# A change to a kernel

A Trainium2 kernel in Tile. Each change is traced through the code before it is run; then its result is given, and at the end why.

## The inputs

The reference program's inputs, by name, type and shape:

~~~text
L0_attn_x: float32 [2, 1024, 512]
L0_attn_wq: float32 [512, 512]
L0_attn_bq: float32 [512]
L0_attn_wk: float32 [512, 512]
L0_attn_bk: float32 [512]
L0_attn_wv: float32 [512, 512]
L0_attn_bv: float32 [512]
L0_attn_wo: float32 [512, 512]
L0_attn_bo: float32 [512]
L0_ffn_W_router: float32 [512, 8]
L0_ffn_W_gate: float32 [512, 1376]
L0_ffn_W_up: float32 [512, 1376]
L0_ffn_W_down: float32 [1376, 512]
L0_ffn_sA_gate: float32 [512, 8]
L0_ffn_sB_gate: float32 [8, 1376]
L0_ffn_sA_up: float32 [512, 8]
L0_ffn_sB_up: float32 [8, 1376]
L0_ffn_sA_down: float32 [1376, 8]
L0_ffn_sB_down: float32 [8, 512]
L0_ffn_A_gate: float32 [8, 512, 8]
L0_ffn_B_gate: float32 [8, 8, 1376]
L0_ffn_A_up: float32 [8, 512, 8]
L0_ffn_B_up: float32 [8, 8, 1376]
L0_ffn_A_down: float32 [8, 1376, 8]
L0_ffn_B_down: float32 [8, 8, 512]
L0_ffn_expert_bias: float32 [8]
~~~

## The kernel

This version passes the check below.

~~~python
from contextlib import ExitStack
import concourse.bass as bass
import concourse.tile as tile
from concourse import mybir
from concourse.bass import ts
from concourse.masks import make_identity
from concourse._compat import with_exitstack
F32 = mybir.dt.float32
AF = mybir.ActivationFunctionType
ALU = mybir.AluOpType
AX = mybir.AxisListType
P = 128
N_HEADS = 16
TOP_K = 2
LN_EPS = 1e-5
DIV_EPS = 1e-8
@with_exitstack
def layer_kernel(
    ctx: ExitStack,
    tc: tile.TileContext,
    x: bass.AP,
    wqT: bass.AP,
    wkT: bass.AP,
    wvT: bass.AP,
    woT: bass.AP,
    bq: bass.AP,
    bk: bass.AP,
    bv: bass.AP,
    w_router: bass.AP,
    ebias: bass.AP,
    w_gate: bass.AP,
    w_up: bass.AP,
    w_down: bass.AP,
    a_gate: bass.AP,
    b_gate: bass.AP,
    a_up: bass.AP,
    b_up: bass.AP,
    a_down: bass.AP,
    b_down: bass.AP,
    out: bass.AP,
):
    nc = tc.nc
    PSUM = bass.MemoryType.PSUM
    DRAM = bass.MemoryType.DRAM
    EN = mybir.EngineType
    ctx.enter_context(tc.manual_schedule(engines={EN.PE, EN.DVE, EN.Activation, EN.Pool}))
    NT, D = x.shape
    DFF = w_gate.shape[1]
    E = w_router.shape[1]
    LR = a_gate.shape[1]
    RANK = LR // (E + 1)
    ER = E * RANK
    SCALE = 1.0 / RANK
    DK = D // N_HEADS
    HPC = P // DK
    NC = D // P
    NTILE = NT // P
    TB = 512
    TPB = TB // P
    NBATCH = 2
    TPBATCH = NTILE // NBATCH
    BT = NT // NBATCH
    FULL = DFF // P
    NP = FULL // 2
    REST = DFF - FULL * P
    RC = slice(FULL * P, DFF)
    SG = P // 32
    HD = D // 2
    UT = TB // 2
    NQ = UT // P
    NPQ = NC // 2
    def by_chunk(w):
        return w.rearrange("(c p) n -> p c n", p=P)
    def pool(stack, name, bufs=1, **k):
        return stack.enter_context(tc.tile_pool(name=name, bufs=bufs, reuse_waits="tile", **k))
    const = pool(ctx, "const")
    dram = ctx.enter_context(tc.tile_pool(name="dram", bufs=1, space=DRAM))
    slots = pool(ctx, "slots")
    def slot(k, shape, name):
        return slots.tile([P, *shape], F32, tag=f"s{k}", name=name)
    h_dram = [[dram.tile([2, P, 4, UT], F32, name=f"h_dram{b}_{j}") for j in range(NP)] for b in range(NBATCH)]
    r_dram = [dram.tile([2, REST, 2, UT], F32, name=f"r_dram{b}") for b in range(NBATCH)]
    q_dram = [[dram.tile([2, P, 4, UT], F32, name=f"q_dram{b}_{j}") for j in range(NPQ)] for b in range(NBATCH)]
    kvo_dram = [dram.tile([P, NC, D], F32, name=f"kvo_dram{b}") for b in range(NBATCH)]
    ffn_stack = ExitStack()
    ffn = pool(ffn_stack, "ffn")
    xnT = [[slot(2 * b + i, [2, BT], f"xnT{b}_{i}") for i in range(2)] for b in range(NBATCH)]
    def xt(b, c, cols):
        return xnT[b][c // 2][:, c % 2, cols]
    p2_stack = ExitStack()
    p2 = pool(p2_stack, "p2")
    p2w = pool(p2_stack, "p2w", bufs=2)
    p1_stack = ExitStack()
    p1 = pool(p1_stack, "p1", side="right")
    p1w = pool(p1_stack, "p1w", bufs=2, side="right")
    ident = const.tile([P, P], F32, name="ident")
    make_identity(nc, ident)
    x_sb = {}
    x_ring = slot(9, [4, D], "x_ring")
    def load_x(i):
        x_sb[i] = x_ring[:, i % 4, :]
        nc.sync.dma_start(out=x_sb[i], in_=x[ts(i, P), :])
    wk_sb = p1.tile([P, NC, D + E], F32, name="wk_sb")
    load_x(0)
    load_x(1)
    nc.scalar.dma_start(out=wk_sb[:, :, D:], in_=by_chunk(w_router))
    bk_sb = p1.tile([P, D], F32, name="bk_sb")
    nc.scalar.dma_start(out=bk_sb, in_=bk.partition_broadcast(P))
    for c in range(NC):
        nc.sync.dma_start(out=wk_sb[:, c, 0:D], in_=wkT[ts(c, P), :])
    load_x(2)
    load_x(3)
    a_in = p1.tile([P, NC, 2, LR], F32, name="a_in")
    for i, a in enumerate((a_gate, a_up)):
        nc.sync.dma_start(out=a_in[:, :, i, :], in_=by_chunk(a))
    ad_sb = const.tile([P, FULL + 1, LR], F32, name="ad_sb")
    nc.sync.dma_start(out=ad_sb[:, 0:FULL, :], in_=by_chunk(a_down[0 : FULL * P, :]))
    nc.sync.dma_start(out=ad_sb[0:REST, FULL, :], in_=a_down[RC, :])
    eb_sb = p2.tile([P, E], F32, name="eb_sb")
    nc.sync.dma_start(out=eb_sb, in_=ebias.partition_broadcast(P))
    bv_sb = p1.tile([P, NC], F32, name="bv_sb")
    with nc.allow_non_contiguous_dma("one column for each chunk"):
        nc.sync.dma_start(out=bv_sb, in_=bv.rearrange("(c p) -> p c", p=P))
    bq_sb = p2.tile([P, NC], F32, name="bq_sb")
    nc.sync.dma_start(out=bq_sb, in_=bq)
    n_sa = 2 * NC + FULL + 1
    n_sat = (n_sa + SG - 1) // SG
    sat = const.tile([P, n_sat, P], F32, name="sat")
    sa = p2.tile([P, n_sat * SG, 32], F32, name="sa")
    ones = p1.tile([P, P], F32, name="ones")
    nc.gpsimd.memset(ones, 1.0)
    ksd = []
    for b in range(NBATCH):
        t = p2.tile([P, 2, NC, 32], F32, name=f"ksd{b}")
        nc.gpsimd.memset(t, 0.0)
        ksd.append(t)
    nc.gpsimd.memset(sa, 0.0)
    agu_sb = p2.tile([P, NC, 2 * ER], F32, name="agu_sb")
    def gather_factors():
        for i in range(2):
            nc.gpsimd.tensor_copy(sa[:, i * NC : (i + 1) * NC, 0:RANK], a_in[:, :, i, ER:LR])
            nc.gpsimd.tensor_copy(agu_sb[:, :, i * ER : (i + 1) * ER], a_in[:, :, i, 0:ER])
        nc.gpsimd.tensor_copy(sa[:, 2 * NC : 2 * NC + FULL, 0:RANK], ad_sb[:, 0:FULL, ER:LR])
        nc.gpsimd.tensor_copy(sa[0:REST, 2 * NC + FULL, 0:RANK], ad_sb[0:REST, FULL, ER:LR])
    before = p2.tile([P, E, E], F32, name="before")
    nc.gpsimd.memset(before, 0.0)
    for e in range(1, E):
        nc.gpsimd.memset(before[:, e, 0:e], 1.0)
    spread = p2.tile([P, 2, P], F32, name="spread")
    def make_spread():
        for c in range(SG):
            rows = slice(c * 32, (c + 1) * 32)
            for g in range(2):
                nc.gpsimd.tensor_copy(
                    spread[rows, g, :].rearrange("p (h k) -> p h k", k=DK),
                    ident[rows, :]
                    .rearrange("p (c h j) -> p c h j", h=HPC, j=32 // HPC)[:, c, :, 4 * g : 4 * g + 1]
                    .to_broadcast([32, HPC, DK]),
                )
    mv = p1.tile([P, NTILE, nc.vector.BN_AGGR_DIM], F32, name="mv")
    rstd = p1.tile([P, NTILE], F32, name="rstd")
    wT = [const.tile([P, BT], F32, name=f"wT{b}") for b in range(NBATCH)]
    psum1 = ExitStack()
    ps_kv_pool = pool(psum1, "ps_kv", space=PSUM)
    ps_pool = [pool(psum1, "ps1", bufs=4, space=PSUM)]
    def bank(name, shape=None):
        return ps_pool[0].tile(shape or [P, TB], F32, tag="ps", name=name)
    def stats(first, n):
        for i in range(first, first + n):
            st = p1w.tile([P, nc.vector.BN_STATS_DIM], F32, tag="st", name=f"st{i}")
            nc.vector.bn_stats(out=st, in_=x_sb[i])
            nc.vector.bn_aggr(out=mv[:, i, :], in_=st)
        sl = slice(first, first + n)
        ve = p1w.tile([P, TPB], F32, tag="ve", name=f"ve{first}")[:, 0:n]
        nc.vector.tensor_scalar_add(ve, mv[:, sl, 1], LN_EPS)
        sd = p1w.tile([P, TPB], F32, tag="sd", name=f"sd{first}")[:, 0:n]
        nc.scalar.activation(sd, ve, AF.Sqrt)
        r0 = p1w.tile([P, TPB], F32, tag="r0", name=f"r0{first}")[:, 0:n]
        nc.vector.reciprocal(r0, sd)
        nt = p1w.tile([P, TPB], F32, tag="nt", name=f"nt{first}")[:, 0:n]
        nc.vector.tensor_mul(nt, r0, r0)
        nc.vector.tensor_mul(nt, nt, ve)
        nc.vector.tensor_scalar(nt, nt, -0.5, 1.5, ALU.mult, ALU.add)
        nc.vector.tensor_mul(rstd[:, sl], r0, nt)
    xns = {}
    def norm(i):
        xns[i] = p1w.tile([P, D], F32, tag="xn", name=f"xn{i}", bufs=4)
        nc.vector.tensor_scalar(
            xns[i], x_sb[i], mv[:, i, 0:1], rstd[:, i : i + 1], ALU.subtract, ALU.mult
        )
    def transpose_x(i):
        pt = bank(f"pt{i}", [P, NC, P])
        for c in range(NC):
            nc.tensor.transpose(pt[:, c, :], xns[i][:, ts(c, P)], ident)
        for k in range(2):
            nc.scalar.copy(xnT[i // TPBATCH][k][:, :, ts(i % TPBATCH, P)], pt[:, 2 * k : 2 * k + 2, :])
    lg = {}
    def project_k(i):
        cols = ts(i % TPBATCH, P)
        pk = [bank(f"pk{i}_{s}", [P, HD + s * E]) for s in range(2)]
        for c in range(NC):
            for s in range(2):
                nc.tensor.matmul(
                    pk[s], xt(i // TPBATCH, c, cols), wk_sb[:, c, s * HD : (s + 1) * HD + s * E],
                    start=(c == 0), stop=(c == NC - 1),
                )
        g, t = i // TPB, i % TPB
        if t == 0:
            lg[g] = p2.tile([P, TPB, E], F32, tag="lg", name=f"lg{g}", bufs=2)
        nc.scalar.copy(lg[g][:, t, :], pk[1][:, HD:])
        kt = p1w.tile([P, D], F32, tag="kt", name=f"kt{i}")
        for s in range(2):
            nc.vector.tensor_add(kt[:, ts(s, HD)], pk[s][:, 0:HD], bk_sb[:, ts(s, HD)])
        ek = p1w.tile([P, D], F32, tag="ek", name=f"ek{i}")
        nc.vector.tensor_scalar_min(ek, kt, 0.0)
        nc.scalar.activation(ek, ek, AF.Exp)
        return kt, ek
    def elu_k(kt, ek):
        nc.vector.scalar_tensor_tensor(kt, kt, 0.0, ek, ALU.max, ALU.add)
    def accumulate(i, pg, ksum, xn, kt):
        j = i % TPBATCH
        if j == 0:
            nc.gpsimd.tensor_copy(ksum, kt)
        else:
            nc.gpsimd.tensor_add(ksum, ksum, kt)
        for m in range(NC):
            nc.tensor.matmul(pg[m], xn[:, ts(m, P)], kt, start=(j == 0), stop=(j == TPBATCH - 1))
    class Finish:
        def __init__(self, b, pg, ksum):
            self.b, self.pg, self.ksum = b, pg, ksum
        def copies(self):
            self.gt = slot(7, [NC, D], f"gt{self.b}")
            for m in range(NC):
                nc.scalar.copy(self.gt[:, m, :], self.pg[m])
        def sums(self):
            pr = bank(f"pr{self.b}")
            nc.tensor.matmul(pr, ones, self.ksum, start=True, stop=True)
            self.ksr = p1.tile([P, D], F32, tag="ksr", name=f"ksr{self.b}")
            nc.scalar.copy(self.ksr, pr)
            pc = bank(f"pc{self.b}", [P, NC])
            for c in range(NC):
                nc.tensor.matmul(pc[:, c : c + 1], self.ksum[:, ts(c, P)], ones[:, 0:1], start=True, stop=True)
            for h in range(HPC):
                rows = slice(h * DK, (h + 1) * DK)
                for g in range(2):
                    nc.vector.tensor_copy(
                        ksd[self.b][rows, g, :, 8 * h + 4 * g : 8 * h + 4 * g + 4],
                        pc[rows, :].unsqueeze(2).to_broadcast([DK, NC, 4]),
                    )
        def values(self):
            self.kvd = p1.tile([P, NC, P], F32, tag="kvd", name=f"kvd{self.b}")
            nc.gpsimd.memset(self.kvd, 0.0)
            pv = bank(f"pv{self.b}", [P, NC, P])
            for c in range(NC):
                for m in range(NC):
                    nc.tensor.matmul(
                        pv[:, c, :], wv_sb[:, m, ts(c, P)], self.gt[:, m, ts(c, P)], start=(m == 0), stop=(m == NC - 1)
                    )
            for c in range(NC):
                for h in range(HPC):
                    rows = slice(h * DK, (h + 1) * DK)
                    at = slice(c * P + h * DK, c * P + (h + 1) * DK)
                    nc.vector.scalar_tensor_tensor(
                        self.kvd[rows, c, rows], self.ksr[rows, at], bv_sb[rows, c : c + 1], pv[rows, c, rows],
                        ALU.mult, ALU.add,
                    )
        def outputs(self):
            for c in range(NC):
                po = bank(f"pko{self.b}_{c}")
                nc.tensor.matmul(po, self.kvd[:, c, :], wo_sb[:, c, :], start=True, stop=True)
                nc.scalar.copy(self.gt[:, c, :], po)
            nc.sync.dma_start(out=kvo_dram[self.b], in_=self.gt)
    def shared_factors(i):
        pa = bank(f"psa{i}")
        nc.tensor.matmul(
            pa[:, 0:P], sa[:, i * SG : (i + 1) * SG, :].rearrange("p s r -> p (s r)"), ident, start=True, stop=True
        )
        nc.scalar.mul(sat[:, i, :], pa[:, 0:P], SCALE)
    def route(n):
        sc = p2.tile([P, TPB, E], F32, tag="sc", name=f"sc{n}")
        nc.scalar.activation(sc, lg[n], AF.Sigmoid)
        bi = p2.tile([P, TPB, E], F32, tag="bi", name=f"bi{n}")
        nc.vector.tensor_add(bi, sc, eb_sb.unsqueeze(1).to_broadcast([P, TPB, E]))
        sh = [P, TPB, E, E]
        bj = bi.unsqueeze(2).to_broadcast(sh)
        be = bi.unsqueeze(3).to_broadcast(sh)
        gt = p2.tile(sh, F32, tag="gt", name=f"gt{n}")
        nc.vector.tensor_tensor(gt, bj, be, ALU.is_gt)
        eq = p2.tile(sh, F32, tag="eq", name=f"eq{n}")
        nc.vector.tensor_tensor(eq, bj, be, ALU.is_equal)
        nc.vector.tensor_mul(eq, eq, before.unsqueeze(1).to_broadcast(sh))
        nc.vector.tensor_add(gt, gt, eq)
        rank = p2.tile([P, TPB, E], F32, tag="rank", name=f"rank{n}")
        nc.vector.tensor_reduce(rank, gt, AX.X, ALU.add)
        ws = p2.tile([P, TPB, E], F32, tag="ws", name=f"ws{n}")
        nc.vector.scalar_tensor_tensor(ws, rank, TOP_K - 0.5, sc, ALU.is_lt, ALU.mult)
        sm = p2.tile([P, TPB], F32, tag="sm", name=f"sm{n}")
        nc.vector.tensor_reduce(sm, ws, AX.X, ALU.add)
        nc.vector.tensor_scalar_add(sm, sm, DIV_EPS)
        nc.vector.reciprocal(sm, sm)
        nc.vector.tensor_scalar_mul(sm, sm, SCALE)
        nc.vector.tensor_mul(ws, ws, sm.unsqueeze(2).to_broadcast([P, TPB, E]))
        wx = p2.tile([P, TPB, 2, ER], F32, tag="wx", name=f"wx{n}")
        for t in range(TPB):
            nc.gpsimd.tensor_copy(
                wx[:, t, :, :].rearrange("p i (e r) -> p i e r", r=RANK),
                ws[:, t, :].unsqueeze(1).unsqueeze(3).to_broadcast([P, 2, E, RANK]),
            )
        return wx
    def weights_across(n, wx):
        pw = bank(f"pw{n}")
        for t in range(TPB):
            nc.tensor.transpose(pw[:, ts(t, P)], wx[:, t, :, :].rearrange("p i r -> p (i r)"), ident)
        nc.scalar.copy(wT[n // 2][:, ts(n % 2, TB)], pw)
    tsum = []
    def token_sums(b):
        b11, b12 = xnT[b][0][:, :, 0:TB], xnT[b][0][:, :, TB:BT]
        b21, b22 = xnT[b][1][:, :, 0:TB], xnT[b][1][:, :, TB:BT]
        ts_ = {1: b11, 2: b21, 3: b22}
        tsum.append(ts_)
        t12 = slot(10 if b == 0 else 9, [2, 2, TB], f"t12_{b}")
        ts_[5], ts_[6] = t12[:, 0], t12[:, 1]
        nc.gpsimd.tensor_sub(ts_[5], b12, b11)
        yield
        nc.gpsimd.tensor_sub(ts_[6], b22, ts_[5])
        yield
        t34 = slot(11, [2, 2, TB], "t34_0") if b == 0 else tsp.tile([P, 2, 2, TB], F32, tag="t2", name="t34_1")
        ts_[7], ts_[4] = t34[:, 0], t34[:, 1]
        nc.gpsimd.tensor_sub(ts_[7], b22, b12)
        yield
        nc.gpsimd.tensor_sub(ts_[4], b21, ts_[6])
        yield
    wqs = []
    def query_weight_sums():
        t = slot(8, [4, 2, HD], "wq_sums")
        a = wq_sb.rearrange("p (k2 k) (m2 m) -> p k2 k m2 m", k=2, m=HD)
        a11, a12, a21, a22 = (a[:, k2, :, m2, :] for m2 in range(2) for k2 in range(2))
        nc.gpsimd.tensor_add(t[:, 0], a21, a22)
        nc.gpsimd.tensor_sub(t[:, 1], t[:, 0], a11)
        nc.gpsimd.tensor_sub(t[:, 2], a11, a21)
        nc.gpsimd.tensor_sub(t[:, 3], a12, t[:, 1])
        wqs.extend((None, a11, a12, t[:, 3], a22, t[:, 0], t[:, 1], t[:, 2]))
    stats(0, 1)
    norm(0)
    stats(1, 1)
    norm(1)
    load_x(4)
    load_x(5)
    transpose_x(0)
    stats(2, 2)
    sums0, sums1 = token_sums(0), token_sums(1)
    late = None
    fin = []
    wx = {}
    for i in range(NTILE):
        if i == 0:
            wv_sb = slot(4, [NC, D], "wv_sb")
            nc.sync.dma_start(out=wv_sb, in_=by_chunk(wvT))
        if i == 1:
            wo_sb = slot(5, [NC, D], "wo_sb")
            nc.sync.dma_start(out=wo_sb, in_=by_chunk(woT))
        if i == 2:
            wq_sb = slot(6, [NC, D], "wq_sb")
            nc.sync.dma_start(out=wq_sb, in_=by_chunk(wqT))
        if i + 1 < NTILE:
            transpose_x(i + 1)
        if i + 2 < NTILE:
            norm(i + 2)
        if i + 6 < NTILE:
            load_x(i + 6)
        kt, ek = project_k(i)
        if i % 2 == 1 and i + 3 < NTILE:
            stats(i + 3, 2)
        n = i // TPB - 1
        if i % TPB == 0 and n >= 0:
            wx[n] = route(n)
        elu_k(kt, ek)
        if i % TPB == 2 and n >= 0:
            weights_across(n, wx[n])
        if i % TPBATCH == 3 and fin:
            fin[0].outputs()
        if i == 1:
            gather_factors()
            make_spread()
        if 3 <= i < 3 + n_sat:
            shared_factors(i - 3)
        if i == 4:
            query_weight_sums()
        if late is not None:
            accumulate(*late)
            if i % TPBATCH == 0:
                fin.append(Finish(i // TPBATCH - 1, late[1], late[2]))
                fin[0].copies()
            if i % TPBATCH == 1 and fin:
                fin[0].sums()
                fin[0].values()
        if i % TPBATCH == 0:
            pg = [ps_kv_pool.tile([P, D], F32, tag=f"pg{m}", name=f"pg{i}_{m}") for m in range(NC)]
            ksum = p1.tile([P, D], F32, tag="ksum", name=f"ksum{i}")
        late = (i, pg, ksum, xns.pop(i), kt)
        if TPBATCH + 2 <= i < TPBATCH + 6:
            next(sums0)
    bgu_sb = ffn.tile([2 * ER, DFF], F32, name="bgu_sb")
    for i, w in enumerate((b_gate, b_up)):
        nc.sync.dma_start(out=bgu_sb[i * ER : (i + 1) * ER, :], in_=w[0:ER, :])
    xa = [ffn.tile([P, BT], F32, name=f"xa{b}") for b in range(NBATCH)]
    bdiff = ffn.tile([2 * ER, NP * P], F32, name="bdiff")
    qt = {}
    def query_unit(b, c, hooks):
        if b == 0:
            q = {(k, g): p2w.tile([P, TB], F32, tag=f"qt{k}{g}", name=f"qt{k}{g}", bufs=1)
                 for k in (c, c + NPQ) for g in range(2)}
        else:
            t = slot(4 + c, [4, TB], f"qt1_{c}")
            q = {(k, g): t[:, 2 * i + g, :] for i, k in enumerate((c, c + NPQ)) for g in range(2)}
        qt.update({(b, k, g): v for (k, g), v in q.items()})
        c11, c12, c21, c22 = (q[k, g] for k in (c, c + NPQ) for g in range(2))
        def product(p):
            pq = bank(f"pq{p}_{b}_{c}")
            for k in range(2):
                nc.tensor.matmul(
                    pq, wqs[p][:, k, ts(c, P)], tsum[b][p][:, k, :], start=(k == 0), stop=(k == 1)
                )
            return pq
        def elu(k, g):
            v = q[k, g]
            eq = p2w.tile([P, TB], F32, tag="tmp", name=f"eq{b}_{k}_{g}", bufs=3)
            nc.vector.tensor_scalar(eq, v, bq_sb[:, k : k + 1], 0.0, ALU.add, ALU.min)
            nc.scalar.activation(v, v, AF.Relu, bias=bq_sb[:, k : k + 1])
            nc.scalar.activation(eq, eq, AF.Exp)
            later(lambda: nc.gpsimd.tensor_add(v, v, eq))
        def hook(name):
            for f in hooks.get(name, ()):
                f()
        nc.scalar.copy(c21, product(1))
        nc.vector.tensor_add(c11, c21, product(2))
        elu(c, 0)
        hook("P2")
        nc.vector.tensor_add(c21, c21, product(6))
        flush()
        hook("P6")
        nc.vector.tensor_add(c12, c21, product(5))
        hook("P5")
        p7 = product(7)
        nc.vector.tensor_add(c22, c12, p7)
        nc.vector.tensor_add(c21, c21, p7)
        elu(c + NPQ, 1)
        hook("P7")
        nc.vector.tensor_add(c12, c12, product(3))
        flush()
        elu(c, 1)
        hook("P3")
        nc.vector.tensor_add(c21, c21, product(4))
        flush()
        elu(c + NPQ, 0)
        hook("P4")
        flush()
    pending = []
    def later(f):
        pending.append(f)
    def flush():
        while pending:
            pending.pop(0)()
    def low_rank_in(n):
        b, g = divmod(n, 2)
        cols = ts(g, TB)
        pa = bank(f"pxa{n}")
        for c in range(NC):
            nc.tensor.matmul(pa, agu_sb[:, c, :], xt(b, c, cols), start=(c == 0), stop=(c == NC - 1))
        nc.vector.tensor_mul(xa[b][:, cols], pa, wT[b][:, cols])
    dens = {}
    def denominators(b):
        pd = bank(f"pd{b}")
        for g in range(2):
            for c in range(NC):
                nc.tensor.matmul(
                    pd[c * 32 : (c + 1) * 32, :], ksd[b][:, g, c, :], qt[b, c, g], start=(g == 0), stop=(g == 1)
                )
        den = p2w.tile([P, TB], F32, tag="den", name=f"den{b}", bufs=1)
        nc.vector.tensor_scalar_add(den, pd, DIV_EPS)
        nc.vector.reciprocal(den, den)
        dens[b] = den
    def attend(b, g):
        pb = []
        for c in range(NC):
            rows = slice(c * 32, (c + 1) * 32)
            pb.append(bank(f"pb{b}_{g}_{c}"))
            nc.tensor.matmul(pb[c], spread[rows, g, :], dens[b][rows, :], start=True, stop=True)
        for c in range(NC):
            v = qt[b, c, g]
            nc.vector.tensor_mul(v, v, pb[c])
            j, i = c % NPQ, c // NPQ
            nc.sync.dma_start(
                out=q_dram[b][j][:, :, 2 * i + g, :].rearrange("s p n -> p s n"),
                in_=v.rearrange("p (s n) -> p s n", n=UT),
            )
    A11, A12, A21, A22, S1, S2, S3, S4 = range(8)
    A_OF = {1: A11, 2: A12, 3: S4, 4: A22, 5: S1, 6: S2, 7: S3}
    wsum = {}
    def load_weights(j):
        ws = []
        for i, w in enumerate((w_gate, w_up)):
            if j % 2 and i == 0:
                t = slot(8, [8, 2 * P], f"w{i}_{j}")
            elif j % 2:
                t = tsp.tile([P, 8, 2 * P], F32, tag="t3", name=f"w{i}_{j}")
            else:
                t = tsp.tile([P, 8, 2 * P], F32, tag=f"t{i}", name=f"w{i}_{j}")
            v = t.rearrange("p s (k m) -> p s k m", m=P)
            for half in range(2):
                f = (j + half * NP) * P
                nc.sync.dma_start(
                    out=v[:, 2 * half : 2 * half + 2, :, :].rearrange("p s k m -> p (s k) m"),
                    in_=by_chunk(w)[:, :, f : f + P],
                )
            ws.append(t)
        sb = ffn.tile([P, 2, 2, P], F32, tag="sb", name=f"sb{j}", bufs=2)
        for i, w in enumerate((b_gate, b_up)):
            for k in range(SG):
                nc.sync.dma_start(
                    out=sb[k * 32 : k * 32 + RANK, i, :, :],
                    in_=w[ER:LR, 0 : 2 * NP * P].rearrange("r (h n) -> r h n", h=2)[:, :, ts(j, P)],
                )
        wsum[j] = (ws, sb)
    def fold_pe(j, i):
        sb = wsum[j][1]
        pf = []
        for k in range(NC):
            rows = slice(k * 32, k * 32 + RANK)
            pf.append(bank(f"pf{i}_{j}_{k}"))
            nc.tensor.matmul(pf[k][:, 0 : 2 * P], sat[rows, i, :], sb[rows, i, :, :], start=True, stop=True)
        return pf
    def fold_dve(j, i, pf):
        t = wsum[j][0][i]
        v = t.rearrange("p s (k m) -> p s k m", m=P)
        for k in range(NC):
            at = v[:, k // 2 : k // 2 + 3 : 2, k % 2, :]
            nc.vector.tensor_add(at, at, pf[k][:, 0 : 2 * P].rearrange("p (h m) -> p h m", h=2))
        nc.vector.tensor_add(t[:, S1, :], t[:, A21, :], t[:, A22, :])
        nc.vector.tensor_sub(t[:, S3, :], t[:, A11, :], t[:, A21, :])
        nc.vector.tensor_sub(t[:, S2, :], t[:, S1, :], t[:, A11, :])
        nc.vector.tensor_sub(t[:, S4, :], t[:, A12, :], t[:, S2, :])
    wx[3] = route(3)
    def last_sums():
        accumulate(*late)
        fin.append(Finish(1, late[1], late[2]))
        fin[1].copies()
        psum1.close()
        ps_pool[0] = pool(ctx, "ps", bufs=8, space=PSUM)
    query_unit(0, 0, {
        "P2": [last_sums],
        "P5": [lambda: fin[1].sums(), lambda: next(sums1), lambda: next(sums1)],
        "P3": [lambda: weights_across(3, wx[3])],
    })
    query_unit(0, 1, {
        "P2": [lambda: fin[1].values()],
        "P7": [lambda: fin[1].outputs()],
    })
    p1_stack.close()
    tsp = pool(ctx, "tsp", side="right")
    load_weights(0)
    for _ in range(2):
        next(sums1)
    nc.gpsimd.tensor_sub(bdiff, bgu_sb[:, 0 : NP * P], bgu_sb[:, NP * P : 2 * NP * P])
    low_rank_in(0)
    denominators(0)
    low_rank_in(1)
    def fold(j, i):
        return lambda: fold_dve(j, i, fold_pe(j, i))
    query_unit(1, 0, {
        "P2": [lambda: attend(0, 0)],
        "P7": [lambda: attend(0, 1)],
    })
    query_unit(1, 1, {
        "P6": [fold(0, 0)],
        "P7": [fold(0, 1)],
    })
    load_weights(1)
    low_rank_in(2)
    denominators(1)
    low_rank_in(3)
    def u_tile(name):
        return up_.tile([P, TB], F32, tag="u", name=name)
    def gated(gate, up, m, tag, store):
        h = hp.tile([P, TB], F32, tag="h", name=f"h{tag}")
        nc.scalar.activation(h[0:m, :], gate[0:m, :], AF.Sigmoid)
        def rest():
            nc.vector.tensor_mul(h[0:m, :], h[0:m, :], gate[0:m, :])
            nc.vector.tensor_mul(h[0:m, :], h[0:m, :], up[0:m, :])
            store(h)
        later(rest)
    def unit(j, b, hooks):
        ws = wsum[j][0]
        tag = f"{j}_{b}"
        f1, f2 = ts(j, P), ts(j + NP, P)
        blk = [ts(0, TB), ts(1, TB)]
        ps = {}
        c = {}
        def low_rank(terms):
            for p, w, cols, g in terms:
                for m in range(2):
                    ps[m, p] = bank(f"p{p}{m}_{tag}")
                    rows = slice(m * ER, (m + 1) * ER)
                    nc.tensor.matmul(ps[m, p], w[rows, cols], xa[b][rows, blk[g]], start=True, stop=False)
        def products(p):
            for m in range(2):
                first = (m, p) not in ps
                if first:
                    ps[m, p] = bank(f"p{p}{m}_{tag}")
                for k in range(2):
                    nc.tensor.matmul(
                        ps[m, p], ws[m][:, A_OF[p], ts(k, P)], tsum[b][p][:, k, :],
                        start=first and k == 0, stop=(k == 1),
                    )
            return ps[0, p], ps[1, p]
        def gate(half, g):
            def store(h):
                nc.sync.dma_start(
                    out=h_dram[b][j][:, :, 2 * half + g, :].rearrange("s p n -> p s n"),
                    in_=h.rearrange("p (s n) -> p s n", n=UT),
                )
            gated(c[0, half, g], c[1, half, g], P, f"{half}{g}_{tag}", store)
        def hook(name):
            for f in hooks.get(name, ()):
                f()
        low_rank([(2, bgu_sb, f1, 0), (5, bgu_sb, f2, 1)])
        u = [u_tile(f"u{m}_{tag}") for m in range(2)]
        u4 = [u_tile(f"v{m}_{tag}") for m in range(2)]
        pp = products(1)
        for m in range(2):
            nc.scalar.copy(u[m], pp[m])
        hook("P1")
        pp = products(2)
        for m in range(2):
            c[m, 0, 0] = u_tile(f"c11{m}_{tag}")
            nc.vector.tensor_add(c[m, 0, 0], u[m], pp[m])
        flush()
        gate(0, 0)
        pp = products(6)
        for m in range(2):
            nc.vector.tensor_add(u[m], u[m], pp[m])
        hook("P6")
        pp = products(5)
        for m in range(2):
            nc.vector.tensor_add(u4[m], u[m], pp[m])
        flush()
        hook("P5")
        pp = products(7)
        for m in range(2):
            c[m, 1, 1] = u_tile(f"c22{m}_{tag}")
            nc.vector.tensor_add(c[m, 1, 1], u4[m], pp[m])
            nc.vector.tensor_add(u[m], u[m], pp[m])
        gate(1, 1)
        hook("P7")
        low_rank([(3, bdiff, f1, 1), (4, bgu_sb, f2, 0)])
        pp = products(3)
        for m in range(2):
            nc.vector.tensor_add(u4[m], u4[m], pp[m])
            c[m, 0, 1] = u4[m]
        flush()
        gate(0, 1)
        pp = products(4)
        for m in range(2):
            nc.vector.tensor_add(u[m], u[m], pp[m])
            c[m, 1, 0] = u[m]
        flush()
        gate(1, 0)
    def rest_weights():
        t = p3.tile([P, 2, NC, REST], F32, name="w_rest")
        sb = p3.tile([P, 2, REST], F32, name="sb_rest")
        for i, (w, bw) in enumerate(((w_gate, b_gate), (w_up, b_up))):
            nc.sync.dma_start(out=t[:, i, :, :], in_=by_chunk(w)[:, :, RC])
            for k in range(SG):
                nc.sync.dma_start(out=sb[k * 32 : k * 32 + RANK, i, :], in_=bw[ER:LR, RC])
        return t, sb
    def fold_rest(i):
        t, sb = w_rest
        pf = []
        for k in range(NC):
            rows = slice(k * 32, k * 32 + RANK)
            pf.append(bank(f"pfr{i}_{k}"))
            nc.tensor.matmul(pf[k][:, 0:REST], sat[rows, i, :], sb[rows, i, :], start=True, stop=True)
        for k in range(NC):
            nc.vector.tensor_add(t[:, i, k, :], t[:, i, k, :], pf[k][:, 0:REST])
    def rest(b):
        ws = w_rest[0]
        ps = {}
        for g in range(2):
            for m in range(2):
                ps[m, g] = bank(f"pr{m}_{b}_{g}")
                rows = slice(m * ER, (m + 1) * ER)
                nc.tensor.matmul(ps[m, g][0:REST, :], bgu_sb[rows, RC], xa[b][rows, ts(g, TB)], start=True, stop=False)
        for g in range(2):
            for m in range(2):
                for k in range(NC):
                    nc.tensor.matmul(
                        ps[m, g][0:REST, :], ws[:, m, k, :], xt(b, k, ts(g, TB)), start=False, stop=(k == NC - 1)
                    )
            flush()
            def store(h, g=g):
                nc.sync.dma_start(
                    out=r_dram[b][:, :, g, :].rearrange("s p n -> p s n"),
                    in_=h[0:REST, :].rearrange("p (s n) -> p s n", n=UT),
                )
            gated(ps[0, g], ps[1, g], REST, f"r{b}_{g}", store)
    B_OF = {1: 0, 2: 2, 3: 3, 4: 7, 5: 4, 6: 5, 7: 6}
    def block_diffs(t):
        nc.gpsimd.tensor_sub(t[:, 4, :], t[:, 1, :], t[:, 0, :])
        nc.gpsimd.tensor_sub(t[:, 5, :], t[:, 3, :], t[:, 4, :])
        nc.gpsimd.tensor_sub(t[:, 6, :], t[:, 3, :], t[:, 1, :])
        nc.gpsimd.tensor_sub(t[:, 7, :], t[:, 2, :], t[:, 5, :])
    wd = []
    def load_down(j, k):
        t = slot(k, [8, 2 * P], f"wd{j}")
        for half in range(2):
            nc.sync.dma_start(
                out=t[:, 2 * half : 2 * half + 2, :].rearrange("p s n -> p (s n)"),
                in_=w_down[ts(j + half * NP, P), :],
            )
        wd.append(t)
    def fold_down(j, half):
        f = j + half * NP
        v = wd[j][:, 2 * half : 2 * half + 2, :].rearrange("p s n -> p (s n)")
        i = 2 * NC + f
        rows = slice(i % SG * 32, i % SG * 32 + RANK)
        pf = bank(f"pfd{f}")
        nc.tensor.matmul(pf, sat[rows, i // SG, :], sb_d[rows, :], start=True, stop=True)
        nc.vector.tensor_add(v, v, pf)
        if half == 1:
            block_diffs(wd[j])
    def load_kvo(b):
        ws = []
        for j in range(NPQ):
            if j == 0:
                t = tsp.tile([P, 8, 2 * P], F32, tag="t3", name=f"kvo{b}_0")
            else:
                t = slot(0, [8, 2 * P], f"kvo{b}_1")
            for half in range(2):
                nc.sync.dma_start(
                    out=t[:, 2 * half : 2 * half + 2, :].rearrange("p s n -> p (s n)"),
                    in_=kvo_dram[b][:, j + half * NPQ, :],
                )
            ws.append(t)
        return ws
    def load_last():
        sb = tsp.tile([P, D], F32, name="sb_d")
        for k in range(SG):
            nc.sync.dma_start(out=sb[k * 32 : k * 32 + RANK, :], in_=b_down[ER:LR, :])
        wdr = tsp.tile([REST + 1, D], F32, name="wdr")
        nc.sync.dma_start(out=wdr[0:REST, :], in_=w_down[RC, :])
        nc.sync.dma_start(out=wdr[REST : REST + 1, :], in_=b_down[LR : LR + 1, :])
        bd = tsp.tile([2 * ER, D], F32, name="bd_sb")
        for i in range(2):
            nc.sync.dma_start(out=bd[i * ER : (i + 1) * ER, :], in_=b_down[0:ER, :])
        return sb, wdr, bd
    def fold_down_rest():
        i = 2 * NC + FULL
        rows = slice(i % SG * 32, i % SG * 32 + RANK)
        pf = bank("pfdr")
        nc.tensor.matmul(pf[0:REST, :], sat[rows, i // SG, 0:REST], sb_d[rows, :], start=True, stop=True)
        nc.vector.tensor_add(wdr[0:REST, :], wdr[0:REST, :], pf[0:REST, :])
    sb_d, wdr, bd_sb = load_last()
    attend(1, 0)
    attend(1, 1)
    p2_stack.close()
    ph3 = ExitStack()
    up_ = pool(ph3, "u", bufs=11)
    hp = pool(ph3, "hp", bufs=4)
    p3 = pool(ph3, "p3")
    RING = ("s1", "s10", "s11", "t0", "t1", "s2", "s3", "s9", "t2")
    NF = NP + NPQ
    feats = {}
    def load_feature(u, i):
        at = RING[(NF * u + i) % len(RING)]
        t = (slots if at[0] == "s" else tsp).tile([P, 8, UT], F32, tag=at, name=f"f{u}_{i}")
        b, s = divmod(u, 2)
        nc.sync.dma_start(out=t[:, 0:4, :], in_=h_dram[b][i][s] if i < NP else q_dram[b][i - NP][s])
        feats[u, i] = t
    def feature_sums(u, i):
        t = feats[u, i]
        nc.vector.tensor_add(t[:, 4, :], t[:, 1, :], t[:, 3, :])
        nc.vector.tensor_sub(t[:, 6, :], t[:, 0, :], t[:, 1, :])
        nc.vector.tensor_sub(t[:, 5, :], t[:, 4, :], t[:, 0, :])
        nc.vector.tensor_sub(t[:, 7, :], t[:, 2, :], t[:, 5, :])
    for j in range(NP):
        if 0 < j < NP - 1:
            load_weights(j + 1)
        if j < NP - 1:
            load_down(j, 4 + j)
        else:
            load_down(j, 8)
        if j == 2:
            w_rest = rest_weights()
        for b in range(NBATCH):
            hooks = {"P5": [lambda j=j, b=b: fold_down(j, b)]}
            if j + 1 < NP:
                hooks["P5"].append(fold(j + 1, b))
            elif b == 0:
                hooks["P6"] = [lambda: fold_rest(0)]
                hooks["P5"].append(lambda: fold_rest(1))
            else:
                hooks["P6"] = [fold_down_rest]
            unit(j, b, hooks)
            if j == NP - 1:
                if b == 1:
                    for i in range(3):
                        feature_sums(0, i)
                    for i in range(3, 5):
                        load_feature(0, i)
                rest(b)
                if b == 0:
                    kvo = load_kvo(0)
                    for t in kvo:
                        block_diffs(t)
                    for i in range(3):
                        load_feature(0, i)
    flush()
    for i in range(3, 5):
        feature_sums(0, i)
    ph3.close()
    ffn_stack.close()
    for i in range(5, NF):
        load_feature(0, i)
        feature_sums(0, i)
    p4w = pool(ctx, "p4w", bufs=2)
    H_OF = {1: 0, 2: 2, 3: 7, 4: 3, 5: 4, 6: 5, 7: 6}
    ORDER = (1, 6, 7, 2, 5, 3, 4)
    d1, d2 = slice(0, HD), slice(HD, D)
    def load_unit(u):
        b, s = divmod(u, 2)
        hr = p4w.tile([REST + 1, 3, UT], F32, tag="hr", name=f"hr{u}")
        nc.gpsimd.memset(hr[REST : REST + 1, :, :], 1.0)
        nc.sync.dma_start(out=hr[0:REST, 0:2, :], in_=r_dram[b][s])
        nc.gpsimd.tensor_sub(hr[:, 2, :], hr[:, 0, :], hr[:, 1, :])
        xr = []
        for g in range(2):
            t = p4w.tile([P, NQ, D], F32, tag=f"xr{g}", name=f"xr{u}_{g}")
            first = b * BT + g * TB + s * UT
            nc.sync.dma_start(out=t, in_=x[first : first + UT, :].rearrange("(q p) d -> p q d", p=P))
            xr.append((t, first))
        return hr, xr
    def emit_unit(u, loaded, last):
        hr, xr = loaded
        b, s = divmod(u, 2)
        ps = {p: bank(f"po{p}_{u}", [P, NQ, HD]) for p in ORDER}
        def term(p, q, lhsT, rhs, start=False, stop=False):
            nc.tensor.matmul(ps[p][:, q, :], lhsT, rhs, start=start, stop=stop, skip_group_check=True)
        def products(n, w):
            f = feats[u, n]
            for p in ORDER:
                for q in range(NQ):
                    term(p, q, f[:, H_OF[p], ts(q, P)], w[:, B_OF[p], :],
                         start=(n == 0 and q == 0), stop=(n == NF - 1 and p in (1, 6, 7)))
        for n in range(NP):
            products(n, wd[n])
            if n == 1 and not last:
                for i in range(2):
                    load_feature(u + 1, i)
                    feature_sums(u + 1, i)
        ph = bank(f"ph{u}", [P, 2, UT])
        for j in range(NP):
            for half in range(2):
                nc.tensor.matmul(
                    ph[half * ER : (half + 1) * ER, :, :], ad_sb[:, j + half * NP, 0:ER],
                    feats[u, j][:, 2 * half : 2 * half + 2, :],
                    start=(j == 0), stop=(j == NP - 1 and half == 1), skip_group_check=True,
                )
        nc.tensor.matmul(
            ph[0:ER, :, :], ad_sb[0:REST, FULL, 0:ER], hr[0:REST, 0:2, :], start=False, stop=True, skip_group_check=True
        )
        had = p4w.tile([P, 3, UT], F32, tag="had", name=f"had{u}")
        nc.vector.tensor_mul(had[:, 0:2, :], ph, wT[b].rearrange("p (g n) -> p g n", g=2)[:, :, ts(s, UT)])
        nc.vector.tensor_sub(had[:, 2, :], had[:, 0, :], had[:, 1, :])
        if not last:
            for i in range(2, NF):
                load_feature(u + 1, i)
        for i in range(NPQ):
            products(NP + i, kvo[i])
        if u == 1:
            kvo_next = load_kvo(1)
            for t in kvo_next:
                block_diffs(t)
            kvo[:] = kvo_next
        def tmp(name):
            return p4w.tile([P, NQ, HD], F32, tag=name, name=f"{name}_{u}")
        (x1, first1), (x2, first2) = xr
        a, u2, u3 = tmp("a"), tmp("u2"), tmp("u3")
        nc.scalar.copy(a, ps[1])
        nc.gpsimd.tensor_add(x1[:, :, d1], x1[:, :, d1], a)
        nc.vector.tensor_add(u2, a, ps[6])
        nc.gpsimd.tensor_add(x1[:, :, d2], x1[:, :, d2], u2)
        nc.vector.tensor_add(u3, u2, ps[7])
        nc.vector.tensor_add(x2[:, :, d2], x2[:, :, d2], u3)
        nc.vector.tensor_add(x2[:, :, d1], x2[:, :, d1], u3)
        for t, w, end in ((hr, wdr, False), (had, bd_sb, True)):
            for p, i, d in ((5, 1, d2), (2, 0, d1), (3, 2, d2), (4, 1, d1)):
                for q in range(NQ):
                    term(p, q, t[:, i, ts(q, P)], w[:, d], stop=end)
        for t, d, p in ((x2, d2, 5), (x1, d2, 5), (x1, d1, 2), (x1, d2, 3), (x2, d1, 4)):
            nc.vector.tensor_add(t[:, :, d], t[:, :, d], ps[p])
            if t is x1 and p == 5:
                continue
            first = first1 if t is x1 else first2
            nc.sync.dma_start(
                out=out[first : first + UT, d].rearrange("(q p) d -> p q d", p=P), in_=t[:, :, d]
            )
        if not last:
            for i in range(2, NF):
                feature_sums(u + 1, i)
    nxt = load_unit(0)
    for u in range(4):
        this = nxt
        if u < 3:
            nxt = load_unit(u + 1)
        emit_unit(u, this, last=(u == 3))
def _laid_out(inputs):
    import numpy as np
    a = {k: np.asarray(v) for k, v in inputs.items()}
    at = {k[len("L0_attn_"):]: v for k, v in a.items() if k.startswith("L0_attn_")}
    ff = {k[len("L0_ffn_"):]: v for k, v in a.items() if k.startswith("L0_ffn_")}
    d = at["x"].shape[-1]
    def side_by_side(A, sA):
        return np.concatenate([A.transpose(1, 0, 2).reshape(A.shape[1], -1), sA], axis=1)
    def stacked(B, *more):
        return np.concatenate([B.reshape(-1, B.shape[2]), *more], axis=0)
    return {
        "x": at["x"].reshape(-1, d),
        "wqT": at["wq"].T,
        "wkT": at["wk"].T,
        "wvT": at["wv"].T,
        "woT": at["wo"].T,
        "bq": at["bq"].reshape(-1, P).T,
        "bk": at["bk"],
        "bv": at["bv"],
        "w_router": ff["W_router"],
        "ebias": ff["expert_bias"],
        "w_gate": ff["W_gate"],
        "w_up": ff["W_up"],
        "w_down": ff["W_down"],
        "a_gate": side_by_side(ff["A_gate"], ff["sA_gate"]),
        "b_gate": stacked(ff["B_gate"], ff["sB_gate"]),
        "a_up": side_by_side(ff["A_up"], ff["sA_up"]),
        "b_up": stacked(ff["B_up"], ff["sB_up"]),
        "a_down": side_by_side(ff["A_down"], ff["sA_down"]),
        "b_down": stacked(ff["B_down"], ff["sB_down"], at["bo"].reshape(1, -1)),
    }
def kernel(**inputs):
    import numpy as np
    import concourse.bacc as bacc
    from concourse.bass_utils import run_bass_kernel_spmd
    shape = np.asarray(inputs["L0_attn_x"]).shape
    nc = bacc.Bacc("TRN2", target_bir_lowering=False, num_devices=1)
    arrays, args = {}, []
    for name, a in _laid_out(inputs).items():
        a = np.ascontiguousarray(a)
        arrays[f"in_{name}_dram"] = a
        args.append(nc.dram_tensor(f"in_{name}_dram", a.shape, mybir.dt.from_np(a.dtype), kind="ExternalInput").ap())
    args.append(nc.dram_tensor("out_0_dram", (shape[0] * shape[1], shape[2]), F32, kind="ExternalOutput").ap())
    with tile.TileContext(nc) as tc:
        layer_kernel(tc, *args)
    r = run_bass_kernel_spmd(nc, [arrays], core_ids=[0])
    return r.results[0]["out_0_dram"].reshape(shape)
~~~

## The check

Each version is built for the chip and then run in the instruction-level simulator with its race detector on. The run must end, and the outputs must be finite and agree with the reference within bounds. A version can fail by a data race, a semaphore race, a deadlock, NaN or inf, wrong values, a read of memory that it has not written, or a refusal by the build. The simulator fills memory that was never written with NaN and refuses most reads of bytes that still belong to an earlier tile. Tile gives a tile its slot at its first write; tiles of one tag take their slots in the order in which the code first writes them, while other ready work may be reordered; a deadlock over slots is found when the kernel is built.

## Change 1, to the kernel above

~~~diff
--- before.py
+++ after.py
@@ -165,11 +165,12 @@
     ps_pool = [pool(psum1, "ps1", bufs=4, space=PSUM)]
     def bank(name, shape=None):
         return ps_pool[0].tile(shape or [P, TB], F32, tag="ps", name=name)
-    def stats(first, n):
+    def moments(first, n):
         for i in range(first, first + n):
             st = p1w.tile([P, nc.vector.BN_STATS_DIM], F32, tag="st", name=f"st{i}")
             nc.vector.bn_stats(out=st, in_=x_sb[i])
             nc.vector.bn_aggr(out=mv[:, i, :], in_=st)
+    def deviations(first, n):
         sl = slice(first, first + n)
         ve = p1w.tile([P, TPB], F32, tag="ve", name=f"ve{first}")[:, 0:n]
         nc.vector.tensor_scalar_add(ve, mv[:, sl, 1], LN_EPS)
@@ -335,20 +336,24 @@
         t = slot(8, [4, 2, HD], "wq_sums")
         a = wq_sb.rearrange("p (k2 k) (m2 m) -> p k2 k m2 m", k=2, m=HD)
         a11, a12, a21, a22 = (a[:, k2, :, m2, :] for m2 in range(2) for k2 in range(2))
+        wqs.extend((None, a11, a12, t[:, 3], a22, t[:, 0], t[:, 1], t[:, 2]))
         nc.gpsimd.tensor_add(t[:, 0], a21, a22)
+        yield
         nc.gpsimd.tensor_sub(t[:, 1], t[:, 0], a11)
+        yield
         nc.gpsimd.tensor_sub(t[:, 2], a11, a21)
+        yield
         nc.gpsimd.tensor_sub(t[:, 3], a12, t[:, 1])
-        wqs.extend((None, a11, a12, t[:, 3], a22, t[:, 0], t[:, 1], t[:, 2]))
-    stats(0, 1)
-    norm(0)
-    stats(1, 1)
-    norm(1)
-    load_x(4)
-    load_x(5)
+        yield
+    for i in range(2):
+        moments(i, 1)
+        deviations(i, 1)
+        norm(i)
+        load_x(i + 4)
     transpose_x(0)
-    stats(2, 2)
-    sums0, sums1 = token_sums(0), token_sums(1)
+    moments(2, 2)
+    deviations(2, 2)
+    wq_sums, sums0, sums1 = query_weight_sums(), token_sums(0), token_sums(1)
     late = None
     fin = []
     wx = {}
@@ -362,19 +367,24 @@
         if i == 2:
             wq_sb = slot(6, [NC, D], "wq_sb")
             nc.sync.dma_start(out=wq_sb, in_=by_chunk(wqT))
-        if i + 1 < NTILE:
+        if 0 < i < NTILE - 1:
             transpose_x(i + 1)
         if i + 2 < NTILE:
             norm(i + 2)
         if i + 6 < NTILE:
             load_x(i + 6)
         kt, ek = project_k(i)
-        if i % 2 == 1 and i + 3 < NTILE:
-            stats(i + 3, 2)
+        if i == 0:
+            transpose_x(1)
+        more = i % 2 == 1 and i + 3 < NTILE
+        if more:
+            moments(i + 3, 2)
+        elu_k(kt, ek)
+        if more:
+            deviations(i + 3, 2)
         n = i // TPB - 1
         if i % TPB == 0 and n >= 0:
             wx[n] = route(n)
-        elu_k(kt, ek)
         if i % TPB == 2 and n >= 0:
             weights_across(n, wx[n])
         if i % TPBATCH == 3 and fin:
@@ -384,8 +394,6 @@
             make_spread()
         if 3 <= i < 3 + n_sat:
             shared_factors(i - 3)
-        if i == 4:
-            query_weight_sums()
         if late is not None:
             accumulate(*late)
             if i % TPBATCH == 0:
@@ -398,6 +406,8 @@
             pg = [ps_kv_pool.tile([P, D], F32, tag=f"pg{m}", name=f"pg{i}_{m}") for m in range(NC)]
             ksum = p1.tile([P, D], F32, tag="ksum", name=f"ksum{i}")
         late = (i, pg, ksum, xns.pop(i), kt)
+        if 3 <= i < 7:
+            next(wq_sums)
         if TPBATCH + 2 <= i < TPBATCH + 6:
             next(sums0)
     bgu_sb = ffn.tile([2 * ER, DFF], F32, name="bgu_sb")
@@ -428,7 +438,8 @@
             nc.vector.tensor_scalar(eq, v, bq_sb[:, k : k + 1], 0.0, ALU.add, ALU.min)
             nc.scalar.activation(v, v, AF.Relu, bias=bq_sb[:, k : k + 1])
             nc.scalar.activation(eq, eq, AF.Exp)
-            later(lambda: nc.gpsimd.tensor_add(v, v, eq))
+            eng = nc.vector if c == NPQ - 1 and (k, g) in ((c, 1), (c + NPQ, 0)) else nc.gpsimd
+            later(lambda: eng.tensor_add(v, v, eq))
         def hook(name):
             for f in hooks.get(name, ()):
                 f()
@@ -545,11 +556,12 @@
         accumulate(*late)
         fin.append(Finish(1, late[1], late[2]))
         fin[1].copies()
+    def eight_banks():
         psum1.close()
         ps_pool[0] = pool(ctx, "ps", bufs=8, space=PSUM)
     query_unit(0, 0, {
         "P2": [last_sums],
-        "P5": [lambda: fin[1].sums(), lambda: next(sums1), lambda: next(sums1)],
+        "P5": [eight_banks, lambda: fin[1].sums(), lambda: next(sums1), lambda: next(sums1)],
         "P3": [lambda: weights_across(3, wx[3])],
     })
     query_unit(0, 1, {
@@ -857,19 +869,23 @@
                 for i in range(2):
                     load_feature(u + 1, i)
                     feature_sums(u + 1, i)
-        ph = bank(f"ph{u}", [P, 2, UT])
-        for j in range(NP):
-            for half in range(2):
+        ph = bank(f"ph{u}", [P, 2, P])
+        chunks = [(feats[u, j][:, 2 * half : 2 * half + 2, :], ad_sb[:, j + half * NP, 0:ER])
+                  for j in range(NP) for half in range(2)]
+        chunks.append((hr[0:REST, 0:2, :], ad_sb[0:REST, FULL, 0:ER]))
+        for n, (f, a) in enumerate(chunks):
+            for q in range(NQ):
                 nc.tensor.matmul(
-                    ph[half * ER : (half + 1) * ER, :, :], ad_sb[:, j + half * NP, 0:ER],
-                    feats[u, j][:, 2 * half : 2 * half + 2, :],
-                    start=(j == 0), stop=(j == NP - 1 and half == 1), skip_group_check=True,
+                    ph[q * ER : (q + 1) * ER, :, :], a, f[:, :, ts(q, P)],
+                    start=(n == 0), stop=(n == len(chunks) - 1), skip_group_check=True,
                 )
-        nc.tensor.matmul(
-            ph[0:ER, :, :], ad_sb[0:REST, FULL, 0:ER], hr[0:REST, 0:2, :], start=False, stop=True, skip_group_check=True
-        )
-        had = p4w.tile([P, 3, UT], F32, tag="had", name=f"had{u}")
-        nc.vector.tensor_mul(had[:, 0:2, :], ph, wT[b].rearrange("p (g n) -> p g n", g=2)[:, :, ts(s, UT)])
+        had = p4w.tile([P, 3, P], F32, tag="had", name=f"had{u}")
+        for q in range(NQ):
+            rows = slice(q * ER, (q + 1) * ER)
+            nc.vector.tensor_mul(
+                had[rows, 0:2, :], ph[rows, :, :],
+                wT[b].rearrange("p (g n) -> p g n", g=2)[rows, :, s * UT + q * P : s * UT + (q + 1) * P],
+            )
         nc.vector.tensor_sub(had[:, 2, :], had[:, 0, :], had[:, 1, :])
         if not last:
             for i in range(2, NF):
@@ -892,10 +908,15 @@
         nc.vector.tensor_add(u3, u2, ps[7])
         nc.vector.tensor_add(x2[:, :, d2], x2[:, :, d2], u3)
         nc.vector.tensor_add(x2[:, :, d1], x2[:, :, d1], u3)
-        for t, w, end in ((hr, wdr, False), (had, bd_sb, True)):
-            for p, i, d in ((5, 1, d2), (2, 0, d1), (3, 2, d2), (4, 1, d1)):
-                for q in range(NQ):
-                    term(p, q, t[:, i, ts(q, P)], w[:, d], stop=end)
+        of = {5: (1, d2), 2: (0, d1), 3: (2, d2), 4: (1, d1)}
+        for p, (i, d) in of.items():
+            for q in range(NQ):
+                term(p, q, hr[:, i, ts(q, P)], wdr[:, d])
+        for p0, p1 in ((5, 2), (2, 5), (3, 4), (4, 3)):
+            for p, q in ((p0, 0), (p1, 1)):
+                i, d = of[p]
+                rows = slice(q * ER, (q + 1) * ER)
+                term(p, q, had[rows, i, :], bd_sb[rows, d], stop=True)
         for t, d, p in ((x2, d2, 5), (x1, d2, 5), (x1, d1, 2), (x1, d2, 3), (x2, d1, 4)):
             nc.vector.tensor_add(t[:, :, d], t[:, :, d], ps[p])
             if t is x1 and p == 5:
~~~

### Trace

1. Hunks in order.
- a. `stats` splits into `moments` (tag `st`, `mv`) and `deviations` (`ve`, `sd`, `r0`, `nt`, `rstd`).
- b. `query_weight_sums` becomes a generator (slot s8, `wqs`); the prologue puts `load_x(4)` between `norm(0)` and `moments(1, 1)`.
- c. Loop: `transpose_x(1)` follows `project_k(0)`; `elu_k` sits between `moments` and `deviations`, before `route`.
- d. `next(wq_sums)` runs at i = 3..6.
- e. Some `elu` adds move to VectorE.
- f. `psum1.close()` and the 8-bank pool move from hook P2 to P5.
- g. `ph` becomes [P, 2, P], split by token quarter q over partitions; `had` becomes [P, 3, P].
- h. The final `had`/`bd_sb` terms use 64-row operands at partitions 0 and 64.

Shapes: four `pf` row groups of 32 give NC = 4, D = 512, HD = 256. BT = 2·TB = 1024, NTILE = 16, TPBATCH = 8. `wx` flattened fills P, so 2·ER = 128, ER = 64. UT = 256, NQ = 2, NPQ = 2.

2. Hunks a, b, c: is a ring row overwritten early? `load_x(4)` writes row 0 after `norm(0)`, the last reader of x0. `load_x(5)` follows `norm(1)`. At i = 1, `norm(3)` precedes `load_x(7)` into row 3, then `moments(4, 2)` reads rows 0 and 1, holding x4 and x5. `norm(4)` at i = 2 reads `rstd[:, 4]`, written by `deviations(4, 2)` at i = 1. The last call is i = 11 for tiles 14 and 15; at i = 13, 16 < 16 is false. Every `rstd` column precedes its `norm`.

3. `transpose_x(1)` after `project_k(0)`: `xns[1]` exists from the prologue, and `project_k(1)` reads its columns one trip later. `pt1` is the fourth `ps` tile (pt0, pk0_0, pk0_1, pt1) in four slots. At i = 14 `transpose_x(15)` still runs since 14 < 15. `elu_k` needs only `kt` and `ek`.

4. Hunk d. The first `next` at i = 3 allocates s8 and reads `wq_sb`, assigned at i = 2. Four calls match four yields. `t[:, 1]` reads `t[:, 0]` from i = 3, and `t[:, 3]` reads `t[:, 1]` from i = 4. The first reader of `wqs` is `query_unit(0, 0)`, after the loop.

5. Hunk e. `v` and `eq` are SBUF tiles starting at partition 0, legal for VectorE. `eng` is local to each `elu` call, so the lambda binds the right engine. Do the three `tmp` slots cycle? For c = 1: eq1 is added at the flush after product 6, eq2 after product 3, eq3 after product 4, eq4 at the last flush. At most two are live, and each add precedes the write that reuses its slot.

6. Hunk f. Products 1, 2, 6 and 5 of `query_unit(0, 0)` now use `ps1`, four slots, each consumed on the line that creates it. `pg` is read by `fin[1].copies()` at P2. At P5, after `tensor_add(c12, c21, product(5))`, no `ps1` or `ps_kv` tile has a later reader. `eight_banks` stands first in the list, so `fin[1].sums()` and `p7` draw from the new pool. The old pools close before the new one opens, so PSUM holds 8 banks at most.

7. Hunk g, matmuls. Chunk n = 0: q = 0 writes `ph[0:64]`, q = 1 writes `ph[64:128]`, both `start=True`; K = 128, M = 64, N = 256 fp32, 1 KiB in one bank. Does the second start clear the first group's bits? The Trainium skill, PSUM — Partial Sum Buffer, states that a starting matmul clears the bank only on the quadrants it writes, and that groups in different quadrants are independent. Quadrants 0-1 and 2-3 are disjoint. The last chunk, `hr[0:REST]`, starts at partition 0 with K = REST and adds into both halves, as each half needs the full sum for its own tokens. These two matmuls share a row tile and differ in column tile. The `(j + half * NP)` pairing matches `h_dram` index `2 * half + g`.

8. Hunk g, weighting. `wx` holds the weights twice (i = 0, 1), so `wT` rows 64..127 repeat rows 0..63. For u = 3 (b = 1, s = 1), q = 1: columns 384:512 of each g, matching feature columns 128:256 of half s = 1. All operands of that multiply start at partition 64, one in PSUM. Both q together write all of `had[:, 0:2, :]` before the subtraction reads 128 partitions. The old form summed two halves over 128 rows of `bd_sb`; the new one uses the full sum over 64 rows, and `bd[i * ER : (i + 1) * ER]` holds `b_down[0:ER]` in both halves. The values agree.

9. Hunk h, flags. `ps[p]` is [P, 2, 256], one bank, started once at `n == 0 and q == 0`. The new terms have no start and add where earlier products set the bits. Each (p, q) for p in 5, 2, 3, 4 gets one `hr` term and one `had` term, with (i, d) as before.

10. Hunk h, row tiles. Operands at rows 0:64 and 64:128 have K = 64 and sit in different row tiles, each writing all 128 output partitions. The same page states that different row tiles may not access one bank at the same time, that software must synchronise them, and that such writes were measured to collide. Issue order on TensorE:
1. (5, q0) rows 0:64, bank ps5
2. (2, q1) rows 64:128, ps2
3. (2, q0) rows 0:64, ps2
4. (5, q1) rows 64:128, ps5
5. (3, q0), ps3
6. (4, q1), ps4
7. (4, q0), ps4
8. (3, q1), ps3

Within each pair the banks differ. Across pairs, matmuls 2 and 3 are adjacent, in different row tiles, into one bank and all four quadrants; 6 and 7 likewise.

11. Does anything order 2 before 3? They write disjoint columns, `ps[2][:, 1, :]` and `ps[2][:, 0, :]`, and neither reads the other's output, so no data dependency joins them. Tile gives two TensorE instructions queue order only, which does not suffice across row tiles. The Trainium skill, TensorE: Matmul & The Clock Gate, states that matmuls start and end in program order, yet those in distinct row groups overlap, starting nanoseconds apart. Matmul 3 queues behind matmul 1 in its own row tile, and matmul 2 starts only just after matmul 1, so it may still be writing ps2 when 3 begins. No semaphore separates them. Elsewhere the kernel gives each row tile its own bank (`pb`, `pf`); hunk h drops that for `ps[p]`. The detector's lines are not printed.

12. Weighing. Steps 2 to 9 close: no early read, no slot cycle, no changed value. One fault remains, met in `emit_unit(0)`: unordered TensorE writes from two row tiles into bank `po2_0`, then `po4_0`. The forecast is a PSUM bank conflict reported as a data race. A pass follows if the ordering through matmul 1's row tile is counted as sufficient.

Verdict before the run: it fails with a data race (chance of passing: 42 in 100).

### Result

The version failed with a data race.

~~~text
PsumBankConflict: PSUM bank conflict (core 0): PE WRITE(po2_0_2949) and the earlier PE WRITE(po2_0_2949) both use PSUM bank 2, partitions 0-31, and nothing orders them: the earlier instruction is PE instruction #1020 and engine PE is only synchronized with PE instructions through #982. PSUM collision: two Tensor Engine matmuls from different row tiles (stationary operands at SBUF partitions 64 and 0, tiling mode 64x128) write the same PSUM bank quadrant (partitions 0-127 and 0-127) without ordering. The PE array runs different row tiles of one tiling mode concurrently; on trn2 this is NRT error 1004 (PSUM_COLLISION) at 4 or more fp32 columns per matmul and silently wrong sums at 1-2 columns.
Prior Instruction I-3119 :  PE Matmult wait:S[DVE_49]>=699 out=[dt.float32@po2_0_2949_set+256:[[512, 128], [1, 256]]] in=[dt.float32@bd_sb_1536_set+32768:[[512, 64], [1, 256]], dt.float32@had0_3058_set+24576:[[384, 64], [1, 128]]] start_tensor_calc=False stop_tensor_calc=True tile_size=(64, 128) tile_position=(64, 0) 
Current Instruction I-3120 :  PE Matmult out=[dt.float32@po2_0_2949_set:[[512, 128], [1, 256]]] in=[dt.float32@bd_sb_1536_set:[[512, 64], [1, 256]], dt.float32@had0_3058_set:[[384, 64], [1, 128]]] start_tensor_calc=False stop_tensor_calc=True tile_size=(64, 128) tile_position=(0, 0) 
~~~

## Trying a fix

Steps 10 and 11 found it: #1020 (partition 64, `po2_0_2949` from column 256) is matmul 2, and the unordered I-3120 (partition 0, same bank) is matmul 3. Here the two 64-row tiles can be given separate banks; regrouping by q keeps the 64-row pairs and also mends `po4_0`.

~~~diff
--- before.py
+++ after.py
@@ -855,7 +855,12 @@
         hr, xr = loaded
         b, s = divmod(u, 2)
-        ps = {p: bank(f"po{p}_{u}", [P, NQ, HD]) for p in ORDER}
+        ps = {p: bank(f"po{p}_{u}", [P, NQ, HD]) for p in (1, 6, 7)}
+        cell = {(p, q): ps[p][:, q, :] for p in (1, 6, 7) for q in range(NQ)}
+        for pair in ((2, 5), (3, 4)):
+            for q in range(NQ):
+                shared = bank(f"po{pair[0]}{pair[1]}_{q}_{u}", [P, 2, HD])
+                cell.update({(p, q): shared[:, i, :] for i, p in enumerate(pair)})
         def term(p, q, lhsT, rhs, start=False, stop=False):
-            nc.tensor.matmul(ps[p][:, q, :], lhsT, rhs, start=start, stop=stop, skip_group_check=True)
+            nc.tensor.matmul(cell[p, q], lhsT, rhs, start=start, stop=stop, skip_group_check=True)
         def products(n, w):
             f = feats[u, n]
@@ -863,5 +868,6 @@
                 for q in range(NQ):
                     term(p, q, f[:, H_OF[p], ts(q, P)], w[:, B_OF[p], :],
-                         start=(n == 0 and q == 0), stop=(n == NF - 1 and p in (1, 6, 7)))
+                         start=(n == 0 and (p in (2, 3) or (p in (1, 6, 7) and q == 0))),
+                         stop=(n == NF - 1 and p in (1, 6, 7)))
         for n in range(NP):
             products(n, wd[n])
@@ -919,5 +925,6 @@
                 term(p, q, had[rows, i, :], bd_sb[rows, d], stop=True)
         for t, d, p in ((x2, d2, 5), (x1, d2, 5), (x1, d1, 2), (x1, d2, 3), (x2, d1, 4)):
-            nc.vector.tensor_add(t[:, :, d], t[:, :, d], ps[p])
+            for q in range(NQ):
+                nc.vector.tensor_add(t[:, q, d], t[:, q, d], cell[p, q])
             if t is x1 and p == 5:
                 continue
~~~

Rows 0:64 now write only the q = 0 banks and rows 64:128 only the q = 1 banks, so no bank sees two 64-row tiles. The count stays at three banks, four shared ones and `ph`, eight in all. The new risk is the start flags: products 2 and 3 come first in `ORDER` and start each shared bank once, while 5 and 4 find clear bits and overwrite. The split adds read the same elements, so a pass is likely. Chance of passing: 88 in 100.

The patched version passed the check.

The run confirms that the regrouped banks leave no unordered writes from two row tiles, in `po2_0`, `po4_0` or any other bank, with the right values; the patched version was not run on a chip. The patch cures the fault and keeps the 64-row pairs. It gives up five whole-bank adds for ten split ones. The forecast's "products 2 and 3 come first in `ORDER`" is false as written: 1, 6 and 7 come first, and 2 and 3 are first only within their shared banks.

## Why change 1 failed

The deciding rule stands in the Trainium skill, PSUM — Partial Sum Buffer: different row tiles of one tiling mode may not write one bank × quadrant at once unless software orders them; here the two wrote disjoint columns. Before the change, `had` was contracted against `bd_sb` over all 128 rows, so no row tiling arose there.

A trn2 chip is exposed to this as well: for such colliding writes the page measured error 1004 at four or more fp32 columns, and these write 256.

The trace in hindsight. Steps 10 and 11 decided it, and both hold. Step 12 names too few banks: matmuls 1 and 4 write `po5_0`, and matmuls 5 and 8 write `po3_0`, also from two row tiles with nothing that orders them. Steps 11 and 12 left open whether the unprinted detector would count matmul 1's row tile as ordering; it does not. The chance of passing was set too high for a fault traced this exactly.

The shapes in step 1 were inferred from the code; the message confirms ER = 64 and HD = 256. The failing run stopped at the first conflict, so those in `po5_0`, `po3_0` and `po4_0` were never reported; the patched version removes them too.

To carry over. When a change cuts matmul operands to partition slices such as 0:64 and 64:128, list the TensorE issue order with row tile and PSUM bank for each matmul. Check that no 32-partition quadrant of a bank receives unordered writes from two row tiles of one tiling mode, across loop trips as well as within one, even at disjoint columns.
